# A change to a kernel

A Trainium2 kernel in raw Bass. Each change is traced through the code before it is run; then its result is given, and at the end why.

## The inputs

From the reference program:

~~~python
kernel_name = 'mk_macaron_d1_jaxref_r8_24dc01'
~~~

The reference program's inputs, by name, type and shape:

~~~text
L0_attn_x: float32 [4, 512, 128]
L0_attn_Wk: float32 [128, 128]
L0_attn_Wq: float32 [128, 128]
L0_attn_Wv: float32 [128, 128]
L0_attn_Wa: float32 [128, 128]
L0_attn_Wb: float32 [128, 128]
L0_ffn_Wqkv: float32 [6, 128, 3072]
L0_ffn_q_scale: float32 [6, 64]
L0_ffn_k_scale: float32 [6, 64]
L0_ffn_Wo: float32 [6, 1024, 128]
L0_ffn_ln_g: float32 [6, 128]
L0_ffn_ln_b: float32 [6, 128]
L0_ffn_W1: float32 [6, 128, 682]
L0_ffn_b1: float32 [6, 682]
L0_ffn_W2: float32 [6, 341, 128]
L0_ffn_b2: float32 [6, 128]
~~~

## The kernel

This version passes the check below.

~~~python
from contextlib import ExitStack
import concourse.bass as bass
from concourse import mybir
F32 = mybir.dt.float32
F32R = mybir.dt.float32r
BF16 = mybir.dt.bfloat16
ALU = mybir.AluOpType
ACT = mybir.ActivationFunctionType
AX_X = mybir.AxisListType.X
P = 128
B, S, D = 4, 512, 128
LAYERS, HEADS, DH, WIN = 6, 16, 64, 32
HALF = DH // 2
GH = P // HALF
GROUPS = HEADS // GH
TILES = S // P
WPT = P // WIN
PAIRS = HEADS // 2
FF = D * 4 * 2 // 3
CHUNKS = [(c, min(P, FF - c)) for c in range(0, FF, P)]
NC = len(CHUNKS)
ITERS = LAYERS * B
SPAN = P + WIN
QK_SCALE = 8.0
LN_EPS = 1e-5
NORM_EPS = 1e-12
MASKED = -1e30
VEC = 6 + 2 * NC + 1
def need(eng, sem, count):
    if not isinstance(count, int) or count > 0:
        eng.wait_ge(sem, count)
def macaron(nc, x_t, w_qk, w_v, w_o, w_1, w_2, vec, rot, mask, ident, a_w, sel, spread_sel, out):
    with ExitStack() as ctx:
        def sb(name, shape, dt=F32):
            return ctx.enter_context(nc.sbuf_tensor(name, shape, dt))
        def ps(name, shape):
            return ctx.enter_context(nc.psum_tensor(name, shape, F32))
        def sem(name):
            return ctx.enter_context(nc.semaphore(name))
        X = sb("X", [P, B, S])
        Z = sb("Z", [P, B, S])
        wqk = sb("wqk", [P, GROUPS, 4, P])
        wv = sb("wv", [P, HEADS * DH])
        wo = sb("wo", [P, PAIRS, D])
        w1 = sb("w1", [P, 2 * FF])
        w2 = sb("w2", [P, NC, D])
        attn_w = sb("attn_w", [P, 5, D])
        vecs = sb("vecs", [P, LAYERS, VEC])
        vqk = sb("vqk", [P, 4])
        vff = sb("vff", [P, VEC - 4])
        rotary = sb("rotary", [P, 4, S])
        cq, sq_, ck, sk = (rotary[:, i, :] for i in range(4))
        identity = sb("identity", [P, P])
        identity16 = sb("identity16", [P, P], BF16)
        mask16 = sb("mask16", [P, 2, 2 * GH * 2 * WIN], BF16)
        head_sel = sb("head_sel", [P, WIN])
        mean_w = sb("mean_w", [P, P])
        xs = sb("xs", [P, S])
        squares = sb("squares", [P, 4, S])
        sumsq = sb("sumsq", [P, 2, S])
        q_terms = sb("q_terms", [P, 4, S])
        k_terms = sb("k_terms", [P, 4, S])
        q_rotated = sb("q_rotated", [P, 2, 2, S])
        k_rotated = sb("k_rotated", [P, 2, S])
        k_normed = sb("k_normed", [P, 2, S])
        khat = sb("khat", [P, 2, GH, WIN + S])
        tok_sums = sb("tok_sums", [P, 2 * TILES, WIN])
        norm2 = sb("norm2", [P, 2 * TILES * GH])
        inv2 = sb("inv2", [P, 2 * TILES * GH])
        inv_q = sb("inv_q", [P, 2, TILES * GH])
        inv_k = sb("inv_k", [P, TILES, GH])
        k_split = sb("k_split", [P, TILES, WIN], F32R)
        turned = sb("turned", [P, TILES * WIN])
        k_rows = sb("k_rows", [P, TILES * WIN], F32R)
        ln_split = sb("ln_split", [P, TILES, WIN], F32R)
        ln_rows = sb("ln_rows", [P, TILES * WIN], F32R)
        row_sel = sb("row_sel", [P, WPT, P], F32R)
        row_max = sb("row_max", [P, TILES * GH])
        row_sum = sb("row_sum", [P, TILES * GH])
        inv_sum = sb("inv_sum", [P, TILES * GH])
        probs = sb("probs", [P, TILES * GH, 2 * WIN])
        probs_t = sb("probs_t", [P, TILES, GH, 2, WIN])
        band = sb("band", [P, TILES, GH, SPAN])
        V = sb("V", [P, TILES, HEADS * DH])
        heads_out = sb("heads_out", [P, PAIRS, S])
        z_mid = sb("z_mid", [P, S])
        z_shift = sb("z_shift", [P, S])
        centred = sb("centred", [P, S])
        ln_sq = sb("ln_sq", [P, S])
        ln_var = sb("ln_var", [P, TILES])
        ln_inv = sb("ln_inv", [P, TILES])
        ln_rstd = sb("ln_rstd", [P, TILES])
        ln_out = sb("ln_out", [P, S])
        ln_aff = sb("ln_aff", [P, S])
        gate = sb("gate", [P, NC, S])
        hidden = sb("hidden", [P, NC, S])
        primer = sb("primer", [P, 3])
        p4 = ps("p4", [P, 4, S])
        pq, pk = p4[:, 0:2, :], p4[:, 2:4, :]
        pS = ps("pS", [P, 2, S])
        pO = ps("pO", [P, S])
        pM = ps("pM", [P, S])
        consts_in, consts_cast, cleared = sem("consts_in"), sem("consts_cast"), sem("cleared")
        wqk_in = [sem(f"wqk_in{g}") for g in range(GROUPS)]
        wv_in, wo_in, wff_in = sem("wv_in"), sem("wo_in"), sem("wff_in")
        xs_ready = sem("xs_ready")
        q_proj, k_proj, squared, paired = sem("q_proj"), sem("k_proj"), sem("squared"), sem("paired")
        q_prod, k_prod, q_rot, k_rot = sem("q_prod"), sem("k_prod"), sem("q_rot"), sem("k_rot")
        summed, by_token, clamped, inverted, rooted = (
            sem("summed"), sem("by_token"), sem("clamped"), sem("inverted"), sem("rooted"))
        k_low, k_rowed, rstd_low, rstd_rowed = sem("k_low"), sem("k_rowed"), sem("rstd_low"), sem("rstd_rowed")
        k_turned, rstd_turned, n_turned = sem("k_turned"), sem("rstd_turned"), sem("n_turned")
        spread_k, k_norm, khat_in = sem("spread_k"), sem("k_norm"), sem("khat_in")
        scored, maxed, shifted, scaled, expd = (sem("scored"), sem("maxed"), sem("shifted"), sem("scaled"), sem("expd"))
        rows_summed, sums_inverted, normed = sem("rows_summed"), sem("sums_inverted"), sem("normed")
        transposed, placed, valued, o_saved = sem("transposed"), sem("placed"), sem("valued"), sem("o_saved")
        v_proj, v_saved = sem("v_proj"), sem("v_saved")
        vqk_set, vff_set = sem("vqk_set"), sem("vff_set")
        o_proj, z_mid_set, z_shifted = sem("o_proj"), sem("z_mid_set"), sem("z_shifted")
        mean_done, centred_set, ln_squared, var_done = (sem("mean_done"), sem("centred_set"), sem("ln_squared"), sem("var_done"))
        var_eps, var_inverted, rstd_set, rstd_spread = (sem("var_eps"), sem("var_inverted"), sem("rstd_set"), sem("rstd_spread"))
        ln_scaled, ln_done = sem("ln_scaled"), sem("ln_done")
        gates_up, values_up, gelu_done, hidden_set = (sem("gates_up"), sem("values_up"), sem("gelu_done"), sem("hidden_set"))
        ff_down, z_done = sem("ff_down"), sem("z_done")
        n_mean, n_centred, n_squared, n_var, n_eps, n_inv, n_rstd, n_low, n_rowed, n_spread, n_done = (
            sem("n_" + s) for s in ("mean", "centred", "squared", "var", "eps", "inv", "rstd", "low", "rowed", "spread", "done"))
        x_updated = sem("x_updated")
        a_kqv, a_k, a_v, a_q, a_ak, a_u, a_aks, a_us, a_scores, a_max, a_exp = (
            sem("a_" + s) for s in ("kqv", "k", "v", "q", "ak", "u", "aks", "us", "scores", "max", "exp"))
        a_sum, a_isum, a_norm, a_tr, a_trs, a_trd, a_out, a_done = (
            sem("a_" + s) for s in ("sum", "isum", "norm", "tr", "trs", "trd", "out", "done"))
        out_stored = sem("out_stored")
        block = ctx.enter_context(nc.Block())
        CONSTS = 8 * 16
        def has(g, back, prev, cur):
            return cur if g >= back else prev
        def batch(t, n):
            return t[:, bass.ds(n % B, 1), :].rearrange("p a s -> p (a s)")
        def emit(body, eng, n0):
            body(n0, prev=False, cur=True)
            with eng.Fori(n0 + 1, n0 + ITERS) as n:
                body(n, prev=True, cur=True)
            body(n0 + ITERS, prev=True, cur=False)
        @block.sync
        def _(sp):
            for dst, src in ((X[:], x_t), (vecs[:], vec), (rotary[:], rot), (identity[:], ident),
                             (squares[:, 0:2, :], mask), (head_sel[:], sel), (squares[:, 2, :], spread_sel),
                             (attn_w[:].rearrange("p a m -> p (a m)"), a_w)):
                sp.dma_start(dst, src).then_inc(consts_in, 16)
            def load_qk(layer, g):
                sp.dma_start(wqk[:, g, :, :].rearrange("p a m -> p (a m)"),
                             w_qk[bass.ds(layer, 1), g, :, :].rearrange("a p m -> p (a m)")).then_inc(wqk_in[g], 16)
            def load_v(layer):
                sp.dma_start(wv[:], w_v[bass.ds(layer, 1), :, :].rearrange("a p m -> p (a m)")).then_inc(wv_in, 16)
            def load_o(layer):
                sp.dma_start(wo[:].rearrange("p a m -> p (a m)"),
                             w_o[bass.ds(layer, 1), :, :].rearrange("a p m -> p (a m)")).then_inc(wo_in, 16)
            def load_ff(layer):
                sp.dma_start(w1[:], w_1[bass.ds(layer, 1), :, :].rearrange("a p m -> p (a m)")).then_inc(wff_in, 16)
                sp.dma_start(w2[:].rearrange("p a m -> p (a m)"),
                             w_2[bass.ds(layer, 1), :, :].rearrange("a p m -> p (a m)")).then_inc(wff_in, 16)
            for g in range(GROUPS):
                load_qk(0, g)
            load_v(0)
            load_o(0)
            load_ff(0)
            sp.wait_ge(cleared, 7)
            def spread(u):
                need(sp, k_norm, u + 1)
                for h in range(GH):
                    sp.dma_start(khat[HALF * h:HALF * (h + 1), :, h, WIN:],
                                 k_normed[HALF * h:HALF * (h + 1), :, :]).then_inc(khat_in, 16)
            def layer_loads(lay, first, last):
                for row in range(B):
                    for g in range(GROUPS):
                        spread(4 * (B * lay + row) + g)
                        if row == 0 and g == 3 and not first:
                            load_o(lay % LAYERS)
                        if row == 1 and g == 0 and not first:
                            load_ff(lay % LAYERS)
                        if row == B - 1 and not last:
                            load_qk((lay + 1) % LAYERS, g)
                            if g == 3:
                                load_v((lay + 1) % LAYERS)
            layer_loads(0, True, False)
            with sp.Fori(1, 2 * LAYERS - 1) as lay:
                layer_loads(lay, False, False)
            layer_loads(2 * LAYERS - 1, False, True)
            sp.wait_ge(x_updated, 2)
            sp.dma_start(out, X[:]).then_inc(out_stored, 16)
            sp.wait_ge(out_stored, 16)
        @block.tensor
        def _(pe):
            mm = nc.tensor.matmul
            pe.wait_ge(consts_in, CONSTS)
            pe.wait_ge(consts_cast, 3)
            pe.wait_ge(cleared, 7)
            def spread(rows):
                by_window = pM[:].rearrange("p (j q t) -> p j q t", j=TILES, q=WPT)
                for q in range(WPT):
                    last = mm(by_window[:, :, q, :], row_sel[:, q, :], rows[:], start=True, stop=True)
                return last
            def layer_norm(k, src):
                need(pe, n_done, k + 1)
                mm(pM[:], mean_w[:], src, start=True, stop=True).then_inc(n_mean, 1)
                need(pe, n_squared, k + 1)
                for j in range(TILES):
                    last = mm(pM[:, j:j + 1], ln_sq[:, P * j:P * (j + 1)], mean_w[:, 0:1], start=True, stop=True)
                last.then_inc(n_var, 1)
                need(pe, n_rowed, k + 1)
                spread(ln_rows).then_inc(n_spread, 1)
            def attention(b):
                wk_, wq_, wv_, wa_, wb_ = (attn_w[:, i, :] for i in range(5))
                need(pe, a_done, b + 1)
                mm(p4[:, 0, :], wk_, batch(Z, b), start=True, stop=True)
                mm(p4[:, 1, :], wq_, batch(Z, b), start=True, stop=True)
                mm(p4[:, 2, :], wv_, batch(Z, b), start=True, stop=True).then_inc(a_kqv, 1)
                need(pe, a_k, b + 1)
                mm(p4[:, 3, :], wa_, squares[:, 0, :], start=True, stop=True).then_inc(a_ak, 1)
                need(pe, a_v, b + 1)
                for j in range(TILES):
                    last = mm(pO[:, P * j:P * (j + 1)], squares[:, 2, P * j:P * (j + 1)], wb_, start=True, stop=True)
                last.then_inc(a_u, 1)
                need(pe, a_aks, b + 1)
                need(pe, a_q, b + 1)
                for i in range(TILES):
                    last = mm(p4[:, i, :], squares[:, 1, P * i:P * (i + 1)], squares[:, 3, :], start=True, stop=True)
                last.then_inc(a_scores, 1)
                need(pe, a_norm, b + 1)
                for j in range(TILES):
                    for i in range(TILES):
                        last = mm(p4[:, j, P * i:P * (i + 1)], q_terms[:, i, P * j:P * (j + 1)], identity[:],
                                  start=True, stop=True)
                last.then_inc(a_tr, 1)
                need(pe, a_trs, b + 1)
                need(pe, a_trd, b + 1)
                need(pe, a_us, b + 1)
                for j in range(TILES):
                    last = mm(pS[:, 0, :], sumsq[:, 0, P * j:P * (j + 1)], k_terms[:, j, :],
                              start=(j == 0), stop=(j == TILES - 1))
                last.then_inc(a_out, 1)
            def spread_keys(u):
                need(pe, k_rowed, u + 1)
                spread(k_rows).then_inc(spread_k, 1)
            def body(n, prev, cur, st):
                for g in range(GROUPS):
                    u = 4 * n + g
                    if cur:
                        need(pe, xs_ready, n + 1 + st)
                        need(pe, wqk_in[g], 16 * (n // B + 1))
                        need(pe, k_prod, u)
                        mm(pk[:, 0, :], wqk[:, g, 2, :], xs[:], start=True, stop=True)
                        mm(pk[:, 1, :], wqk[:, g, 3, :], xs[:], start=True, stop=True).then_inc(k_proj, 1)
                        if g in (1, 2):
                            spread_keys(u - 1)
                        need(pe, q_prod, u)
                        mm(pq[:, 0, :], wqk[:, g, 0, :], xs[:], start=True, stop=True)
                        mm(pq[:, 1, :], wqk[:, g, 1, :], xs[:], start=True, stop=True).then_inc(q_proj, 1)
                    def values(pair):
                        need(pe, o_saved, 2 * (u - 3) + pair)
                        if pair == 0:
                            need(pe, placed, u - 2)
                            need(pe, v_saved, 2 * TILES * (n + 1 if g == 3 else n))
                        for hh in range(2):
                            h = 2 * pair + hh
                            feat = (GH * ((g - 3) % GROUPS) + h) * DH
                            for j in range(TILES):
                                wide = min(SPAN, S - P * j)
                                last = mm(pO[DH * hh:DH * (hh + 1), P * j:P * j + wide],
                                          V[:, j, feat:feat + DH], band[:, j, h, 0:wide],
                                          start=(j == 0), stop=(j == TILES - 1), skip_group_check=True)
                        last.then_inc(valued, 1)
                    def scores(half):
                        qr = q_rotated[:, (g - 1) % 2, :, :]
                        mm(pS[:, half, :], identity16[:], mask16[:, half, :], start=True, stop=False,
                           skip_group_check=True)
                        for j in range(2):
                            cols = j * GH * 2 * WIN
                            for ab in range(2):
                                for q in range(WPT):
                                    w = WPT * (2 * half + j) + q
                                    last = mm(pS[WIN * q:WIN * (q + 1), half, cols:cols + GH * 2 * WIN],
                                              qr[:, ab, WIN * w:WIN * (w + 1)],
                                              khat[:, ab, :, WIN * w:WIN * (w + 2)],
                                              start=False, stop=(ab == 1), skip_group_check=True)
                        return last
                    if has(g, 3, prev, cur):
                        values(0)
                    if g == 3 and prev:
                        need(pe, ln_squared, n)
                        need(pe, centred_set, n)
                        for j in range(TILES):
                            last = mm(pM[:, j:j + 1], ln_sq[:, P * j:P * (j + 1)], mean_w[:, 0:1], start=True, stop=True)
                        last.then_inc(var_done, 1)
                    if has(g, 3, prev, cur):
                        values(1)
                    if cur:
                        need(pe, paired, 2 * u + 2)
                        need(pe, k_norm, u)
                        if g == 0:
                            need(pe, z_done, n)
                        if g == 3 and prev:
                            need(pe, var_eps, n)
                        if g == 3 and not prev:
                            need(pe, v_saved, 2 * TILES * (n + 1))
                        for qk in range(2):
                            by_window = sumsq[:, qk, :].rearrange("p (j q t) -> p j q t", j=TILES, q=WPT)
                            for q in range(WPT):
                                last = mm(pM[WIN * q:WIN * (q + 1), P * qk:P * (qk + 1)], head_sel[:],
                                          by_window[:, :, q, :], start=True, stop=True, skip_group_check=True)
                        last.then_inc(summed, 1)
                    if has(g, 1, prev, cur):
                        need(pe, shifted, u - 1)
                        need(pe, q_rot, u)
                        need(pe, khat_in, 16 * GH * u)
                        scores(0)
                    if g == 3 and prev:
                        need(pe, rstd_rowed, n)
                        if cur:
                            need(pe, by_token, u + 1)
                        spread(ln_rows).then_inc(rstd_spread, 1)
                    if has(g, 1, prev, cur):
                        scores(1).then_inc(scored, 1)
                    if cur:
                        if g == 3 and prev:
                            need(pe, ln_scaled, n)
                        if g >= 2:
                            spread_keys(u)
                    if g == 2 and prev:
                        need(pe, wo_in, 16 * ((n - 1) // B + 1))
                        need(pe, o_saved, 8 * n)
                        for i in range(PAIRS):
                            last = mm(pO[:], wo[:, i, :], heads_out[:, i, :], start=(i == 0), stop=(i == PAIRS - 1))
                        last.then_inc(o_proj, 1)
                    if g == 2 and cur:
                        need(pe, wv_in, 16 * (n // B + 1))
                        need(pe, k_norm, u + 1)
                        for c in range(2 * TILES):
                            j, half = divmod(c, 2)
                            if c == 1 and prev:
                                need(pe, z_mid_set, n)
                            if c >= 2:
                                need(pe, v_saved, 2 * TILES * n + c - 1)
                            mm((pM if c % 2 == 0 else pO)[:], xs[:, P * j:P * (j + 1)], wv[:, S * half:S * (half + 1)],
                               start=True, stop=True).then_inc(v_proj, 1)
                    if g == 2 and prev:
                        need(pe, z_shifted, n)
                        if cur:
                            need(pe, v_saved, 2 * TILES * (n + 1))
                        mm(pM[:], mean_w[:], z_shift[:], start=True, stop=True).then_inc(mean_done, 1)
                    if g == 3 and prev:
                        need(pe, ln_done, n)
                        need(pe, wff_in, 32 * ((n - 1) // B + 1))
                        for c, bank in enumerate((pq[:, 0, :], pq[:, 1, :], pk[:, 0, :])):
                            if cur:
                                need(pe, q_prod if c < 2 else k_prod, u + 1)
                            f, m = CHUNKS[c]
                            mm(bank[0:m, :], w1[:, FF + f:FF + f + m], ln_aff[:], start=True, stop=True)\
                                .then_inc(gates_up, 1)
                        need(pe, o_saved, 2 * (u - 3) + 2 if cur else 8 * n)
                        if cur:
                            need(pe, k_norm, u + 1)
                        for c, bank in enumerate((pk[:, 1, :], pM[:], pO[:])):
                            f, m = CHUNKS[c]
                            mm(bank[0:m, :], w1[:, f:f + m], ln_aff[:], start=True, stop=True).then_inc(values_up, 1)
                        need(pe, hidden_set, NC * n)
                        for c in range(NC):
                            m = CHUNKS[c][1]
                            last = mm(pM[:], w2[0:m, c, :], hidden[0:m, c, :], start=(c == 0), stop=(c == NC - 1))
                        last.then_inc(ff_down, 1)
            with pe.Fori(0, B) as b:
                layer_norm(b, batch(X, b))
            emit(lambda n, prev, cur: body(n, prev, cur, 0), pe, 0)
            pe.wait_ge(x_updated, 1)
            with pe.Fori(0, B) as b:
                layer_norm(B + b, batch(X, b))
            pe.wait_ge(n_done, 2 * B + 1)
            with pe.Fori(0, B) as b:
                attention(b)
            pe.wait_ge(a_done, B + 1)
            with pe.Fori(0, B) as b:
                layer_norm(2 * B + b, batch(X, b))
            emit(lambda n, prev, cur: body(n, prev, cur, 1), pe, ITERS)
        @block.scalar
        def _(act):
            run = nc.scalar.activation
            act.wait_ge(cleared, 7)
            def root_rstd():
                run(ln_split[:, :, 0:GH], ln_inv[:].unsqueeze(2).to_broadcast([P, TILES, GH]), ACT.Sqrt)
                return run(ln_rstd[:], ln_inv[:], ACT.Sqrt)
            def layer_norm(k):
                need(act, n_centred, k + 1)
                run(ln_sq[:], centred[:], ACT.Square).then_inc(n_squared, 1)
                need(act, n_inv, k + 1)
                root_rstd().then_inc(n_rstd, 1)
            def attention(b):
                need(act, a_kqv, b + 1)
                run(squares[:, 0, :], p4[:, 0, :], ACT.Copy).then_inc(a_k, 1)
                run(squares[:, 2, :], p4[:, 2, :], ACT.Copy).then_inc(a_v, 1)
                need(act, a_ak, b + 1)
                run(squares[:, 3, :], p4[:, 3, :], ACT.Copy).then_inc(a_aks, 1)
                need(act, a_max, b + 1)
                for i in range(TILES):
                    last = run(q_terms[:, i, :], p4[:, i, :], ACT.Exp, bias=row_max[:, i:i + 1])
                last.then_inc(a_exp, 1)
                need(act, a_tr, b + 1)
                run(k_terms[:, 0:2, :], p4[:, 0:2, :], ACT.Copy).then_inc(a_trs, 1)
            def shift_in(n, n_ready):
                need(act, z_done, n_ready + 1)
                run(xs[0:D // 2, :], batch(Z, n)[0:D // 2, :], ACT.Copy)
                run(xs[D // 2:D, 1:S], batch(Z, n)[D // 2:D, 0:S - 1], ACT.Copy).then_inc(xs_ready, 1)
            def body(n, prev, cur):
                for g in range(GROUPS):
                    u = 4 * n + g
                    g3 = (g - 3) % GROUPS
                    def save_values(pair):
                        need(act, valued, 2 * (u - 3) + pair + 1)
                        run(heads_out[:, 2 * g3 + pair, :], pO[:], ACT.Copy).then_inc(o_saved, 1)
                    def place():
                        need(act, transposed, u - 1)
                        need(act, valued, 2 * (u - 2))
                        for q in range(WPT):
                            rows = slice(WIN * q, WIN * (q + 1))
                            run(band[rows, :, :, WIN * q:WIN * (q + 1)], probs_t[rows, :, :, 1, :], ACT.Copy)
                        for q in range(1, WPT):
                            rows = slice(WIN * q, WIN * (q + 1))
                            run(band[WIN * (q - 1):WIN * q, :, :, WIN * q:WIN * (q + 1)],
                                probs_t[rows, :, :, 0, :], ACT.Copy)
                        run(band[P - WIN:P, 0:TILES - 1, :, P:SPAN], probs_t[0:WIN, 1:TILES, :, 0, :], ACT.Copy)\
                            .then_inc(placed, 1)
                    if cur:
                        need(act, k_proj, u + 1)
                        need(act, paired, 2 * u - 1)
                        run(squares[:, 0:2, :], pk, ACT.Square).then_inc(squared, 1)
                        need(act, q_proj, u + 1)
                        need(act, paired, 2 * u)
                        run(squares[:, 2:4, :], pq, ACT.Square).then_inc(squared, 1)
                    if g == 3 and cur:
                        need(act, v_proj, 2 * TILES * (n + 1))
                        shift_in(n + 1, n - 1)
                    if has(g, 3, prev, cur):
                        if g == 3:
                            need(act, o_proj, n)
                        save_values(0)
                    if has(g, 2, prev, cur):
                        need(act, scaled, u - 1)
                        run(probs[:], probs[:], ACT.Exp, scale=QK_SCALE).then_inc(expd, 1)
                    if has(g, 3, prev, cur):
                        save_values(1)
                    if g == 3 and prev:
                        need(act, var_inverted, n)
                        root_rstd().then_inc(rstd_set, 1)
                    if cur:
                        need(act, inverted, u + 1)
                        need(act, scaled, u - 1)
                        need(act, k_rowed, u)
                        keys = inv2[:, TILES * GH:].rearrange("p (j h) -> p j h", h=GH)
                        run(k_split[:, :, 0:GH], keys, ACT.Sqrt)
                        run(inv_k[:], keys, ACT.Sqrt)
                        run(inv_q[:, g % 2, :], inv2[:, 0:TILES * GH], ACT.Sqrt).then_inc(rooted, 1)
                    if has(g, 2, prev, cur) and g < 3:
                        place()
                    if g == 2 and cur:
                        need(act, valued, 8 * n)
                        for c in range(2 * TILES):
                            j, half = divmod(c, 2)
                            need(act, v_proj, 2 * TILES * n + c + 1)
                            run(V[:, j, S * half:S * (half + 1)], (pM if c % 2 == 0 else pO)[:], ACT.Copy)\
                                .then_inc(v_saved, 1)
                    if g == 2 and prev:
                        need(act, centred_set, n)
                        run(ln_sq[:], centred[:], ACT.Square).then_inc(ln_squared, 1)
                    if g == 3 and prev:
                        need(act, ln_scaled, n)
                        need(act, z_done, n)
                        run(ln_aff[:], ln_out[:], ACT.Identity, bias=vff[:, 1:2]).then_inc(ln_done, 1)
                        for c, bank in enumerate((pq[:, 0, :], pq[:, 1, :], pk[:, 0, :])):
                            m = CHUNKS[c][1]
                            need(act, gates_up, NC * (n - 1) + c + 1)
                            run(gate[0:m, c, :], bank[0:m, :], ACT.Gelu, bias=vff[0:m, 3 + NC + c:4 + NC + c])\
                                .then_inc(gelu_done, 1)
                    if has(g, 2, prev, cur) and g == 3:
                        place()
            with act.Fori(0, B) as b:
                layer_norm(b)
            act.wait_ge(n_done, B + 1)
            shift_in(0, 0)
            emit(body, act, 0)
            with act.Fori(0, B) as b:
                layer_norm(B + b)
            with act.Fori(0, B) as b:
                attention(b)
            with act.Fori(0, B) as b:
                layer_norm(2 * B + b)
            act.wait_ge(n_done, 3 * B + 1)
            shift_in(ITERS, ITERS)
            emit(body, act, ITERS)
        @block.vector
        def _(dve):
            v = nc.vector
            v.memset(khat[:], 0.0).then_inc(cleared, 1)
            v.memset(band[:], 0.0).then_inc(cleared, 1)
            v.memset(xs[:], 0.0).then_inc(cleared, 1)
            v.memset(z_shift[:], 0.0).then_inc(cleared, 1)
            v.memset(mean_w[:], 1.0 / D).then_inc(cleared, 1)
            v.memset(k_split[:].bitcast(F32), 0.0).then_inc(cleared, 1)
            v.memset(ln_split[:].bitcast(F32), 0.0).then_inc(cleared, 1)
            for i, primed in enumerate((z_done, n_done, a_done)):
                v.memset(primer[:, i:i + 1], 0.0).then_inc(primed, 1)
            dve.wait_ge(consts_in, CONSTS)
            v.tensor_copy(identity16[:], identity[:]).then_inc(consts_cast, 1)
            v.tensor_copy(mask16[:], squares[:, 0:2, :]).then_inc(consts_cast, 1)
            v.tensor_copy(row_sel[:].rearrange("p q m -> p (q m)"), squares[:, 2, :]).then_inc(consts_cast, 1)
            dve.wait_ge(cleared, 7)
            def rows_of(split, value, rows, low, turned_, count):
                v.tensor_tensor(split[:, :, GH:2 * GH], value, split[:, :, 0:GH].bitcast(F32), ALU.subtract)\
                    .then_inc(low, 1)
                need(dve, low, count)
                v.transpose(turned[:], split[:].bitcast(F32).rearrange("p j r -> p (j r)")).then_inc(turned_, 1)
                need(dve, turned_, count)
                return v.tensor_copy(rows[:], turned[:])
            def layer_norm(k, src, dst):
                need(dve, n_mean, k + 1)
                need(dve, n_done, k + 1)
                v.tensor_tensor(centred[:], src, pM[:], ALU.subtract).then_inc(n_centred, 1)
                need(dve, n_var, k + 1)
                v.tensor_scalar(ln_var[:], pM[:, 0:TILES], LN_EPS, None, ALU.add).then_inc(n_eps, 1)
                need(dve, n_eps, k + 1)
                v.reciprocal(ln_inv[:], ln_var[:]).then_inc(n_inv, 1)
                need(dve, n_rstd, k + 1)
                rows_of(ln_split, ln_rstd[:].unsqueeze(2).to_broadcast([P, TILES, GH]), ln_rows, n_low, n_turned, k + 1)\
                    .then_inc(n_rowed, 1)
                need(dve, n_spread, k + 1)
                v.tensor_tensor(dst, centred[:], pM[:], ALU.mult).then_inc(n_done, 1)
            def attention(b):
                need(dve, a_kqv, b + 1)
                v.tensor_copy(squares[:, 1, :], p4[:, 1, :]).then_inc(a_q, 1)
                need(dve, a_u, b + 1)
                v.tensor_copy(sumsq[:, 0, :], pO[:]).then_inc(a_us, 1)
                need(dve, a_scores, b + 1)
                v.tensor_reduce(row_max[:, 0:TILES], p4[:], AX_X, ALU.max, negate=True).then_inc(a_max, 1)
                need(dve, a_exp, b + 1)
                v.reduce_sum(row_sum[:, 0:TILES], q_terms[:], AX_X).then_inc(a_sum, 1)
                need(dve, a_sum, b + 1)
                v.reciprocal(inv_sum[:, 0:TILES], row_sum[:, 0:TILES]).then_inc(a_isum, 1)
                need(dve, a_isum, b + 1)
                v.tensor_tensor(q_terms[:], q_terms[:], inv_sum[:, 0:TILES].unsqueeze(2).to_broadcast([P, TILES, S]),
                                ALU.mult).then_inc(a_norm, 1)
                need(dve, a_tr, b + 1)
                v.tensor_copy(k_terms[:, 2:4, :], p4[:, 2:4, :]).then_inc(a_trd, 1)
                need(dve, a_out, b + 1)
                v.tensor_tensor(batch(X, b), batch(X, b), pS[:, 0, :], ALU.add).then_inc(a_done, 1)
            def body(n, prev, cur, st):
                if cur:
                    need(dve, k_prod, 4 * n)
                    layer = n // B - LAYERS * st
                    v.tensor_copy(vqk[:], vecs[:, bass.ds(layer, 1), 0:4].rearrange("p a c -> p (a c)"))\
                        .then_inc(vqk_set, 1)
                    need(dve, vqk_set, n + 1)
                for g in range(GROUPS):
                    u = 4 * n + g
                    def terms(dst, src, vcol, cos, sin, which=(0, 1, 2, 3)):
                        for i in which:
                            half, table = ((0, cos), (1, sin), (1, cos), (0, sin))[i]
                            last = v.scalar_tensor_tensor(out=dst[:, i, :], in0=src[:, half, :],
                                                          scalar=vqk[:, vcol + half:vcol + half + 1], in1=table,
                                                          op0=ALU.mult, op1=ALU.mult)
                        return last
                    if cur:
                        need(dve, squared, 2 * u + 1)
                        need(dve, k_rot, u)
                        terms(k_terms, pk, 2, ck, sk).then_inc(k_prod, 1)
                    if has(g, 2, prev, cur):
                        need(dve, expd, u - 1)
                        v.reduce_sum(row_sum[:], probs[:], AX_X).then_inc(rows_summed, 1)
                        need(dve, rows_summed, u - 1)
                        v.reciprocal(inv_sum[:], row_sum[:]).then_inc(sums_inverted, 1)
                    if g == 3 and prev:
                        need(dve, var_done, n)
                        v.tensor_scalar(ln_var[:], pM[:, 0:TILES], LN_EPS, None, ALU.add).then_inc(var_eps, 1)
                        need(dve, var_eps, n)
                        v.reciprocal(ln_inv[:], ln_var[:]).then_inc(var_inverted, 1)
                    if cur:
                        need(dve, summed, u + 1)
                        need(dve, clamped, u)
                        v.transpose(tok_sums[:].rearrange("p a b -> p (a b)"), pM[:, 0:2 * P]).then_inc(by_token, 1)
                        need(dve, by_token, u + 1)
                        need(dve, inverted, u)
                        v.tensor_scalar(norm2[:].rearrange("p (a h) -> p a h", h=GH), tok_sums[:, :, 0:GH],
                                        NORM_EPS ** 2, None, ALU.max).then_inc(clamped, 1)
                        need(dve, clamped, u + 1)
                        need(dve, rooted, u)
                        v.reciprocal(inv2[:], norm2[:]).then_inc(inverted, 1)
                        need(dve, squared, 2 * u + 2)
                        need(dve, q_rot, u)
                        terms(q_terms, pq, 0, cq, sq_, (0, 1))
                        need(dve, rooted, u + 1)
                        need(dve, spread_k, u)
                        rows_of(k_split, inv_k[:], k_rows, k_low, k_turned, u + 1).then_inc(k_rowed, 1)
                        terms(q_terms, pq, 0, cq, sq_, (2, 3)).then_inc(q_prod, 1)
                    if g == 3 and prev:
                        need(dve, rstd_set, n)
                        rows_of(ln_split, ln_rstd[:].unsqueeze(2).to_broadcast([P, TILES, GH]), ln_rows, rstd_low, rstd_turned, n)\
                            .then_inc(rstd_rowed, 1)
                    if has(g, 2, prev, cur):
                        need(dve, normed, u - 1)
                        need(dve, placed, u - 2)
                        v.transpose(probs_t[:].rearrange("p j h b t -> p (j h b t)"),
                                    probs[:].rearrange("p r s -> p (r s)")).then_inc(transposed, 1)
                    if g == 3 and prev:
                        need(dve, rstd_spread, n)
                        v.scalar_tensor_tensor(out=ln_out[:], in0=centred[:], scalar=vff[:, 0:1], in1=pM[:],
                                               op0=ALU.mult, op1=ALU.mult).then_inc(ln_scaled, 1)
                    if has(g, 1, prev, cur):
                        need(dve, scored, u)
                        scores = pS[:].rearrange("p b (r s) -> p (b r) s", s=2 * WIN)
                        v.reduce_max(row_max[:], scores, AX_X).then_inc(maxed, 1)
                        need(dve, maxed, u)
                        need(dve, transposed, u - 1)
                        v.tensor_tensor(probs[:], scores, row_max[:].unsqueeze(2).to_broadcast([P, TILES * GH, 2 * WIN]),
                                        ALU.subtract).then_inc(shifted, 1)
                    if cur:
                        need(dve, spread_k, u + 1)
                        need(dve, k_rot, u + 1)
                        need(dve, khat_in, 16 * GH * u)
                        v.tensor_tensor(k_normed[:], k_rotated[:], pM[:].unsqueeze(1).to_broadcast([P, 2, S]),
                                        ALU.mult).then_inc(k_norm, 1)
                    if g == 2 and prev:
                        need(dve, z_done, n)
                        layer = (n - 1) // B - LAYERS * st
                        v.tensor_copy(vff[:], vecs[:, bass.ds(layer, 1), 4:].rearrange("p a c -> p (a c)"))\
                            .then_inc(vff_set, 1)
                        need(dve, o_proj, n)
                        v.tensor_tensor(z_mid[:], batch(Z, n - 1), pO[:], ALU.add).then_inc(z_mid_set, 1)
                        need(dve, z_mid_set, n)
                        v.tensor_copy(z_shift[0:D // 2, :], z_mid[0:D // 2, :])
                        v.tensor_copy(z_shift[D // 2:D, 1:S], z_mid[D // 2:D, 0:S - 1]).then_inc(z_shifted, 1)
                        need(dve, z_shifted, n)
                        need(dve, mean_done, n)
                        v.tensor_tensor(centred[:], z_shift[:], pM[:], ALU.subtract).then_inc(centred_set, 1)
                    if g == 3 and prev:
                        need(dve, vff_set, n)
                        for c, bank in enumerate((pk[:, 1, :], pM[:], pO[:])):
                            m = CHUNKS[c][1]
                            need(dve, gelu_done, NC * (n - 1) + c + 1)
                            need(dve, values_up, NC * (n - 1) + c + 1)
                            v.scalar_tensor_tensor(out=hidden[0:m, c, :], in0=bank[0:m, :], scalar=vff[0:m, 3 + c:4 + c],
                                                   in1=gate[0:m, c, :], op0=ALU.add, op1=ALU.mult)\
                                .then_inc(hidden_set, 1)
                        need(dve, ff_down, n)
                        v.scalar_tensor_tensor(out=batch(Z, n - 1), in0=pM[:], scalar=vff[:, 2:3], in1=z_mid[:],
                                               op0=ALU.add, op1=ALU.add).then_inc(z_done, 1)
            with dve.Fori(0, B) as b:
                layer_norm(b, batch(X, b), batch(Z, b))
            dve.wait_ge(n_done, B + 1)
            emit(lambda n, prev, cur: body(n, prev, cur, 0), dve, 0)
            dve.wait_ge(z_done, ITERS + 1)
            v.scalar_tensor_tensor(out=X[:], in0=Z[:], scalar=0.5, in1=X[:], op0=ALU.mult, op1=ALU.add)\
                .then_inc(x_updated, 1)
            dve.wait_ge(x_updated, 1)
            with dve.Fori(0, B) as b:
                layer_norm(B + b, batch(X, b), batch(Z, b))
            with dve.Fori(0, B) as b:
                attention(b)
            dve.wait_ge(a_done, B + 1)
            with dve.Fori(0, B) as b:
                layer_norm(2 * B + b, batch(X, b), batch(Z, b))
            dve.wait_ge(n_done, 3 * B + 1)
            emit(lambda n, prev, cur: body(n, prev, cur, 1), dve, ITERS)
            dve.wait_ge(z_done, 2 * ITERS + 1)
            v.scalar_tensor_tensor(out=X[:], in0=Z[:], scalar=0.5, in1=X[:], op0=ALU.mult, op1=ALU.add)\
                .then_inc(x_updated, 1)
        @block.gpsimd
        def _(pool):
            tt = nc.gpsimd.tensor_tensor
            def body(n, prev, cur):
                for g in range(GROUPS):
                    u = 4 * n + g
                    if has(g, 2, prev, cur):
                        need(pool, shifted, u - 1)
                        need(pool, rooted, u - 1)
                        tt(probs[:], probs[:], inv_q[:, g % 2, :].unsqueeze(2).to_broadcast([P, TILES * GH, 2 * WIN]),
                           ALU.mult).then_inc(scaled, 1)
                    if cur:
                        for i, qk in enumerate((1, 0)):
                            need(pool, squared, 2 * u + i + 1)
                            need(pool, summed, u)
                            tt(sumsq[:, qk, :], squares[:, 2 * i, :], squares[:, 2 * i + 1, :], ALU.add)\
                                .then_inc(paired, 1)
                        need(pool, k_prod, u + 1)
                        need(pool, k_norm, u)
                        tt(k_rotated[:, 0, :], k_terms[:, 0, :], k_terms[:, 1, :], ALU.subtract)
                        tt(k_rotated[:, 1, :], k_terms[:, 2, :], k_terms[:, 3, :], ALU.add).then_inc(k_rot, 1)
                    if has(g, 2, prev, cur):
                        need(pool, sums_inverted, u - 1)
                        tt(probs[:], probs[:], inv_sum[:].unsqueeze(2).to_broadcast([P, TILES * GH, 2 * WIN]), ALU.mult)\
                            .then_inc(normed, 1)
                    if cur:
                        need(pool, q_prod, u + 1)
                        need(pool, scored, u - 1)
                        qr = q_rotated[:, g % 2, :, :]
                        tt(qr[:, 0, :], q_terms[:, 0, :], q_terms[:, 1, :], ALU.subtract)
                        tt(qr[:, 1, :], q_terms[:, 2, :], q_terms[:, 3, :], ALU.add).then_inc(q_rot, 1)
            emit(body, pool, 0)
            pool.wait_ge(a_done, B + 1)
            emit(body, pool, ITERS)
def kernel(**inputs):
    import numpy as np
    import concourse.bacc as bacc
    from concourse.bass_utils import run_bass_kernel_spmd
    a = {k: np.asarray(x) for k, x in inputs.items()}
    f = lambda name: a["L0_ffn_" + name]
    w = f("Wqkv").reshape(LAYERS, D, 3, GROUPS, GH, 2, HALF)
    vec = np.zeros((P, LAYERS, VEC), np.float32)
    for c, name in ((0, "q_scale"), (2, "k_scale")):
        halves = f(name).reshape(LAYERS, 2, HALF).transpose(2, 0, 1)
        vec[:, :, c:c + 2] = np.tile(halves, (GH, 1, 1))
    vec[:, :, 4], vec[:, :, 5], vec[:, :, 6] = f("ln_g").T, f("ln_b").T, f("b2").T
    b1 = f("b1")
    w2 = np.zeros((LAYERS, P, NC, D), np.float32)
    for c, (at, m) in enumerate(CHUNKS):
        vec[0:m, :, 7 + c] = b1[:, at:at + m].T
        vec[0:m, :, 7 + NC + c] = b1[:, FF + at:FF + at + m].T
        w2[:, 0:m, c] = f("W2")[:, at:at + m]
    half = np.arange(0, DH, 2, dtype=np.float32)
    inv_freq = (1.0 / np.float32(10000.0) ** (half / np.float32(DH))).astype(np.float32)
    t = np.arange(S, dtype=np.float32)
    angle = (inv_freq[:, None] * t[None, :]).astype(np.float32)
    base = ((half + np.float32(0.4 * DH)) / np.float32(1.4 * DH)).astype(np.float32)
    scale = (base[:, None] ** ((t - S // 2) / (WIN // 2))[None, :]).astype(np.float32)
    cos, sin = np.cos(angle), np.sin(angle)
    rot = np.stack([cos * scale, sin * scale, cos * (1 / scale), sin * (1 / scale)], 1).astype(np.float32)
    rot = np.tile(rot, (GH, 1, 1))
    r, s = np.arange(P)[:, None] % WIN, np.arange(2 * WIN)[None, :]
    allowed = (s >= r) & (s <= r + WIN)
    mask = np.where(allowed, 0.0, MASKED).astype(np.float32)[:, None, None, :]
    mask = np.broadcast_to(mask, (P, TILES, GH, 2 * WIN)).copy()
    mask[0:WIN, 0, :, 0:WIN] = MASKED
    sel = (np.arange(P)[:, None] // HALF == np.arange(WIN)[None, :]).astype(np.float32)
    row = np.arange(P)[:, None] % WIN
    spread_sel = (row < 2 * GH) & (row % GH == np.arange(P)[None, :] // HALF)
    spread_sel = np.stack([spread_sel & (np.arange(P)[:, None] // WIN == q) for q in range(WPT)], 1)
    arrays = {
        "x_t": a["L0_attn_x"].transpose(2, 0, 1),
        "w_qk": w[:, :, 0:2].transpose(0, 3, 1, 2, 5, 4, 6).reshape(LAYERS, GROUPS, D, 4 * P),
        "w_v": f("Wqkv")[:, :, 2 * HEADS * DH:],
        "w_o": f("Wo").reshape(LAYERS, PAIRS, P, D).transpose(0, 2, 1, 3).reshape(LAYERS, P, PAIRS * D),
        "w_1": f("W1"),
        "w_2": w2.reshape(LAYERS, P, NC * D),
        "vec": vec,
        "rot": rot,
        "mask": mask.reshape(P, 2, S),
        "ident": np.eye(P, dtype=np.float32),
        "a_w": np.concatenate([a["L0_attn_W" + c].T for c in "kqvab"], 1),
        "sel": sel,
        "spread_sel": spread_sel.reshape(P, WPT * P).astype(np.float32),
    }
    arrays = {k: np.ascontiguousarray(x) for k, x in arrays.items()}
    nc = bacc.Bacc("TRN2", target_bir_lowering=False, num_devices=1)
    args = {k: nc.dram_tensor(k + "_dram", x.shape, F32, kind="ExternalInput").ap() for k, x in arrays.items()}
    out = nc.dram_tensor("out_dram", (P, B, S), F32, kind="ExternalOutput").ap()
    macaron(nc, **args, out=out)
    r = run_bass_kernel_spmd(nc, [{k + "_dram": x for k, x in arrays.items()}], core_ids=[0])
    return np.ascontiguousarray(r.results[0]["out_dram"].transpose(1, 2, 0))
~~~

## The check

Each version is built for the chip and then run in the instruction-level simulator with its race detector on. The run must end, and the outputs must be finite and agree with the reference within bounds. A version can fail by a data race, a semaphore race, a deadlock, NaN or inf, wrong values, a read of memory that it has not written, or a refusal by the build. The simulator fills memory that was never written with NaN and refuses most reads of bytes that still belong to an earlier tile.

## Change 1, to the kernel above

~~~diff
--- before.py
+++ after.py
@@ -16,6 +16,8 @@
 TILES = S // P
 WPT = P // WIN
 PAIRS = HEADS // 2
+V_COLS = GH * DH
+V_CHUNKS = (2, 2, 4, 0)
 FF = D * 4 * 2 // 3
 CHUNKS = [(c, min(P, FF - c)) for c in range(0, FF, P)]
 NC = len(CHUNKS)
@@ -252,6 +254,7 @@
                         mm(pk[:, 0, :], wqk[:, g, 2, :], xs[:], start=True, stop=True)
                         mm(pk[:, 1, :], wqk[:, g, 3, :], xs[:], start=True, stop=True).then_inc(k_proj, 1)
                         if g in (1, 2):
+                            need(pe, v_saved, 2 * u)
                             spread_keys(u - 1)
                         need(pe, q_prod, u)
                         mm(pq[:, 0, :], wqk[:, g, 0, :], xs[:], start=True, stop=True)
@@ -260,7 +263,7 @@
                         need(pe, o_saved, 2 * (u - 3) + pair)
                         if pair == 0:
                             need(pe, placed, u - 2)
-                            need(pe, v_saved, 2 * TILES * (n + 1 if g == 3 else n))
+                            need(pe, v_saved, 8 * n if not cur else 2 * u + 2 if g == 3 else 2 * u)
                         for hh in range(2):
                             h = 2 * pair + hh
                             feat = (GH * ((g - 3) % GROUPS) + h) * DH
@@ -301,8 +304,7 @@
                             need(pe, z_done, n)
                         if g == 3 and prev:
                             need(pe, var_eps, n)
-                        if g == 3 and not prev:
-                            need(pe, v_saved, 2 * TILES * (n + 1))
+                        need(pe, v_saved, 2 * u + 2 if g == 3 else 2 * u)
                         for qk in range(2):
                             by_window = sumsq[:, qk, :].rearrange("p (j q t) -> p j q t", j=TILES, q=WPT)
                             for q in range(WPT):
@@ -332,21 +334,29 @@
                         for i in range(PAIRS):
                             last = mm(pO[:], wo[:, i, :], heads_out[:, i, :], start=(i == 0), stop=(i == PAIRS - 1))
                         last.then_inc(o_proj, 1)
-                    if g == 2 and cur:
+                    if g < 3 and cur:
                         need(pe, wv_in, 16 * (n // B + 1))
-                        need(pe, k_norm, u + 1)
-                        for c in range(2 * TILES):
-                            j, half = divmod(c, 2)
-                            if c == 1 and prev:
+                        if g == 2:
+                            need(pe, k_norm, u + 1)
+                        else:
+                            need(pe, by_token, u + 1)
+                            if has(g, 3, prev, cur):
+                                need(pe, o_saved, 2 * (u - 3) + 2)
+                        for c in range(V_CHUNKS[g]):
+                            if c == 1 and g == 2 and prev:
                                 need(pe, z_mid_set, n)
                             if c >= 2:
-                                need(pe, v_saved, 2 * TILES * n + c - 1)
-                            mm((pM if c % 2 == 0 else pO)[:], xs[:, P * j:P * (j + 1)], wv[:, S * half:S * (half + 1)],
-                               start=True, stop=True).then_inc(v_proj, 1)
+                                need(pe, v_saved, 2 * u + c - 1)
+                            for jj in range(2):
+                                j = 2 * (c % 2) + jj
+                                heads = V_COLS * (g + c // 2)
+                                last = mm((pM if c % 2 == 0 else pO)[:, V_COLS * jj:V_COLS * (jj + 1)],
+                                          xs[:, P * j:P * (j + 1)], wv[:, heads:heads + V_COLS], start=True, stop=True)
+                            last.then_inc(v_proj, 1)
                     if g == 2 and prev:
                         need(pe, z_shifted, n)
                         if cur:
-                            need(pe, v_saved, 2 * TILES * (n + 1))
+                            need(pe, v_saved, 2 * u + 4)
                         mm(pM[:], mean_w[:], z_shift[:], start=True, stop=True).then_inc(mean_done, 1)
                     if g == 3 and prev:
                         need(pe, ln_done, n)
@@ -436,7 +446,7 @@
                         need(act, paired, 2 * u)
                         run(squares[:, 2:4, :], pq, ACT.Square).then_inc(squared, 1)
                     if g == 3 and cur:
-                        need(act, v_proj, 2 * TILES * (n + 1))
+                        need(act, v_proj, 2 * u + 2)
                         shift_in(n + 1, n - 1)
                     if has(g, 3, prev, cur):
                         if g == 3:
@@ -460,12 +470,13 @@
                         run(inv_q[:, g % 2, :], inv2[:, 0:TILES * GH], ACT.Sqrt).then_inc(rooted, 1)
                     if has(g, 2, prev, cur) and g < 3:
                         place()
-                    if g == 2 and cur:
-                        need(act, valued, 8 * n)
-                        for c in range(2 * TILES):
-                            j, half = divmod(c, 2)
-                            need(act, v_proj, 2 * TILES * n + c + 1)
-                            run(V[:, j, S * half:S * (half + 1)], (pM if c % 2 == 0 else pO)[:], ACT.Copy)\
+                    if g < 3 and cur:
+                        need(act, valued, 2 * u - 6 if g < 2 else 2 * u - 4)
+                        for c in range(V_CHUNKS[g]):
+                            j, heads = 2 * (c % 2), V_COLS * (g + c // 2)
+                            need(act, v_proj, 2 * u + c + 1)
+                            run(V[:, j:j + 2, heads:heads + V_COLS],
+                                (pM if c % 2 == 0 else pO)[:].rearrange("p (j f) -> p j f", j=2), ACT.Copy)\
                                 .then_inc(v_saved, 1)
                     if g == 2 and prev:
                         need(act, centred_set, n)
~~~

### Trace

**Step 1. The hunks.**
1. Constants: `V_COLS` = 4·64 = 256 and `V_CHUNKS` = (2, 2, 4, 0).
2. PE, g in (1, 2): a new wait `v_saved >= 2*u` before `spread_keys(u - 1)`, which writes pM.
3. `values`: the `v_saved` count changes (V, pO).
4. PE before the `summed` matmuls (pM): `v_saved` is now waited on at every g.
5. PE V projection: moved from g == 2 to g < 3. It reads xs and wv, writes pM and pO, and increments `v_proj`.
6. PE before the mean matmul: count `2*u + 4`.
7. ACT before `shift_in` (xs): `v_proj` count `2*u + 2`.
8. ACT V save: g < 3, new `valued` counts, V written two token tiles at a time.

**Step 2. Do the counts agree?** With u = 4n+g, the total before g=0 is 8n = 2u. Before g=1 it is 8n+2 = 2u, and before g=2 it is 8n+4 = 2u. After g=2 it is 8n+8, which is `2*u + 4` at g=2 and `2*u + 2` at g=3. For n=0 the ACT waits are `v_proj` 1, 2, then 3, 4, then 5 to 8. For n=5 they are 41 to 48. The second phase opens at n=24 with 193, following 192 from n=0..23. The drain call has cur=False, adds none, and waits for 8n=192. All agree.

**Step 3. Is V fully covered?** `heads = V_COLS * (g + c // 2)`: g=0 gives columns 0–255, g=1 gives 256–511, and g=2 gives 512–767 for c=0,1 and 768–1023 for c=2,3. PE uses `j = 2 * (c % 2) + jj`, so even chunks hold tiles 0,1 and odd chunks hold tiles 2,3. ACT writes `V[:, j:j + 2, ...]` from the bank viewed as (j=2, f=256), the same layout. Both operands are [128, 2, 256]. `values` reads `feat = (GH*group + h)*DH`, which is 256·group onwards. Values and indices match.

**Step 4. Two `start=True` matmuls in one bank.** The second clears the first's written bits. The Trainium skill's PSUM page says only bits are cleared, not data, and neither half accumulates afterwards. Each half is 256 fp32, 512 per bank together, so the bank is exactly filled. A later `values` begins with `start=(j == 0)` and clears the bits again in its own quadrants.

**Step 5. V overwritten before its last read?** `values` at iteration u serves unit u-3 and brings `valued` to 2u-4.
- g=0 writes group 0, last read as unit 4(n-1) = u-4, which needs valued 2(u-3) = 2u-6. The line waits for that.
- g=1 writes group 1, last read as unit 4(n-1)+1 = u-4, again 2u-6.
- g=2 writes groups 2 and 3. Group 3 was unit u-3, which needs 2u-4 = 8n. The line waits for that.

At n=0 the counts are negative or zero integers and `need` skips them. At n=24 they are at most 192, already reached.

**Step 6. V read before it is written?** Group 0 is read at g=3 with `v_saved` 8n+8. Groups 1, 2 and 3 are read at the next n with at least 8(n_next). The drain waits for 8n. Closed.

**Step 7. pO.** At g=0 and g=1, chunk 1 overwrites the result of `values(1)`. With prev, `need(pe, o_saved, 2 * (u - 3) + 2)` covers both saves by ACT. Without prev there are no values before g=3: at g=1 pO holds the g=0 chunk, closed by the `v_saved 2*u` wait. At g=2 with prev, pO holds the output projection, and c=1 waits for `z_mid_set`. Without prev, `v_saved` 8n+4 has been waited on. c=3 waits for 2u+2, meaning chunk 1 is saved. In the other direction, `values(0)` at g=1, 2, 3 waits for 2u, 2u and 2u+2, so ACT has finished reading. On entry to phase two the last pO reader was the DVE copy behind `a_us`, which PE waited on.

**Step 8. pM at g=0 and g=1.** The order on PE is the `summed` matmuls, then the V chunk, then `spread_keys(u)` in the next iteration. Does the V chunk overrun the DVE transpose of the sums? `need(pe, by_token, u + 1)` closes it. Does `spread_keys` overrun ACT's read? The new `v_saved 2*u` in the next iteration closes it. The next `summed` waits for `k_norm` u, so DVE has finished the key spread. At g=2, c=0 waits for `k_norm` u+1 and c=2 waits for 2u+1. The mean waits for 8n+8. Var at g=3 waits for `centred_set`. The removed wait for not-prev at g=3 is contained in the new unconditional one with 8n+8. At g=0, `z_done` n covers the feed-forward reads. No pair of engines meets in one bank.

**Step 9. xs and wv.** V matmuls now start at g=0, after `xs_ready` n+1. ACT rewrites xs at g=3 only after v_proj 8n+8. `load_v` is issued after `k_norm` for g=3 of row 3. That follows `spread_k` at g=3, which PE issues after the last V matmul; the TensorE page of the Trainium skill says MATMULs start and complete in program order. PE now waits for `wv_in` 16·(n//B+1) at g=0 of the new layer. At n=4 that is 32, and the sync queue issued the load after k_norm 16, needing nothing from n=4. For n=24 the wait is 112, the seventh load, issued at lay=5. No cycle.

**Step 10. Deadlock through the early saves?** Take u=5 (n=1, g=1). PE waits for v_saved 10, which is ACT's V save in iteration 4. Before it, ACT needs inverted 5, transposed 3 and valued 4 for `place`, then valued 2 and v_proj 9, 10.
- DVE issues transposed 3 in its iteration 4, before its wait for spread_k 5. That transpose needs placed 2, from ACT iteration 3, and normed 3.
- Pool reaches normed 3 in iteration 4 after k_rot 5, which needs k_prod 5 and k_norm 4.
- PE's V chunk in iteration 4 needs shifted 3, q_rot 4, khat_in 256, by_token 5 and o_saved 4. ACT saves those values before the V save.

None waits on spread_k 5. At g=2, ACT's c=1 save waits for PE, which waits for `z_mid_set`. DVE makes that after k_norm u+1 and o_proj, and `spread_keys(u)` precedes both on PE. No cycle there either. At n=0, `place` first runs at g=2 with transposed 1 and valued 0, and the V saves at g=0 and g=1 need only v_proj.

**Step 11. Races on semaphores and operand legality.** `v_proj` is incremented by PE alone and `v_saved` by ACT alone. Fori expressions such as `2*u + c - 1` have the same form as the existing ones, and the smallest loop value of 2u-6 is 2. ACT reads fp32 PSUM and writes SBUF, which is allowed. No memory is added.

**Step 12. Weighing.** No fault was found. The riskiest new access is the V chunk in pM between the token sums and the delayed key spread. It is closed by `need(pe, by_token, u + 1)` before it and `need(pe, v_saved, 2 * u)` after it. The forecast is that the version passes.

Verdict before the run: it passes the check (chance of passing: 93 in 100).

### Result

The version passed the check.

## Why change 1 passed

A near version failed with a data race:

~~~text
PsumBankConflict: PSUM bank conflict (core 0): Activation READ(pO) and the earlier PE WRITE(pO) both use PSUM bank 6, partitions 0-31, and nothing orders them: the earlier instruction is PE instruction #176 and engine Activation is only synchronized with PE instructions through #168.
Prior Instruction I-633 :  PE Matmult out=[dt.float32@pO_set+384:[[512, 64], [1, 128]]] in=[dt.float32@band_set+1920:[[2560, 128], [1, 128]], dt.float32@V_set+3072:[[4096, 128], [1, 64]]] start_tensor_calc=False stop_tensor_calc=True tile_size=(128, 64) tile_position=(0, 0) 
[cut]
~~~

From that version to this one:

~~~diff
--- before.py
+++ after.py
@@ -264,5 +264,5 @@
                         if pair == 0:
                             need(pe, placed, u - 2)
-                            need(pe, v_saved, 2 * u - 4)
+                            need(pe, v_saved, 8 * n if not cur else 2 * u + 2 if g == 3 else 2 * u)
                         for hh in range(2):
                             h = 2 * pair + hh
~~~

The easiest place to break is pO in the first body of a phase. At n=0, g=2, the last V chunk (c=3) goes into pO, and ACT's save of it makes `v_saved` 8. PE's own waits in that loop reach only 2u+c-1 = 6. At g=3, `values(0)` then writes pO. `placed` 1 does not help, since ACT runs `place()` before its V saves at g=2, and the `o_saved` count is 0. With `prev`, the mean matmul's wait for 8n+8 covers it; without `prev`, only `need(pe, v_saved, 8 * n if not cur else 2 * u + 2 if g == 3 else 2 * u)` does, asking for 8.

The near version asked for `2 * u - 4` = 2, enough for V's group 0 but not for pO. The message names that write: V_set+3072 is tile 3, feature 0, and band_set+1920 is tile 3, head 0, so group 0 at g=3. The reader is likely the c=3 save: four projection matmuls and four of `values(0)` fit the gap from #168 to #176. The message supplies the deciding rule: two engines using one PSUM bank and the same partitions must be ordered. The Trainium skill's PSUM page likewise asks for guarding by bank and quadrant. This version has not been run on a chip.

The trace in hindsight. The forecast was right. Step 7 decided it: it traced pO in both directions and gave `values(0)` at g=3 the count 2u+2, which is 8n+8, so ACT has finished reading. Step 6 independently gave 8n+8 for group 0 of V. Step 12 ranked the pM chunk as riskiest, while the near version's run shows what the pO wait prevents; its two pM lines do hold. The pass settles, for the simulator, the deadlock question of step 10.

To carry over. When a projection is split into chunks through a shared PSUM bank, check each wait count for the bank's last reader as well as for the data consumed, especially in the peeled first body, where waits under `prev` are absent.
